# A change to a kernel

A Trainium2 kernel in raw Bass. Each change is traced through the code before it is run; then its result is given, and at the end why.

## The inputs

The reference program's inputs, by name, type and shape:

~~~text
x: float32 [8, 128, 512]
ctx_4096: float32 [8, 128, 512]
mask_Bx1x4096_ff1: float32 [8, 1, 512]
L0_xattn_Wq: float32 [64, 128]
L0_xattn_bq: float32 [64]
L0_xattn_Wk: float32 [64, 128]
L0_xattn_bk: float32 [64]
L0_xattn_Wv: float32 [64, 128]
L0_xattn_bv: float32 [64]
L0_xattn_Wo: float32 [128, 64]
L0_xattn_bo: float32 [128]
L0_ffn_gate_w: float32 [16, 512]
L0_ffn_bias: float32 [16]
L0_ffn_Wg: float32 [16, 256, 512]
L0_ffn_Wu: float32 [16, 256, 512]
L0_ffn_Wd: float32 [16, 512, 256]
L0_ffn_Sg: float32 [256, 512]
L0_ffn_Su: float32 [256, 512]
L0_ffn_Sd: float32 [512, 256]
L1_xattn_Wq: float32 [512, 512]
L1_xattn_bq: float32 [512]
L1_xattn_Wk: float32 [512, 512]
L1_xattn_bk: float32 [512]
L1_ffn_W: float32 [512, 512]
L1_ffn_bias: float32 [512]
L1_ffn_calib_min: float32 [512]
L1_ffn_calib_max: float32 [512]
L2_xattn_Wq: float32 [512, 512]
L2_xattn_Wk: float32 [512, 128]
L2_xattn_Wv: float32 [512, 128]
L2_xattn_Wo: float32 [512, 512]
L2_ffn_A: float32 [8, 16, 512]
L2_ffn_B: float32 [8, 512, 16]
L2_ffn_Wr: float32 [8, 512]
L2_ffn_br: float32 [8]
L3_ffn_gate_w: float32 [512, 8]
L3_ffn_up_w: float32 [512, 1024]
L3_ffn_down_w: float32 [1024, 512]
L3_ffn_fc1_w: float32 [512, 256]
L3_ffn_fc2_w: float32 [256, 512]
L3_ffn_expert_w: float32 [256, 256]
L3_ffn_ln_gamma: float32 [512]
L3_ffn_ln_beta: float32 [512]
~~~

## The kernel

This version passes the check below. Parts that the changes do not touch are left out, as marked.

~~~python
import concourse.bass as bass
from concourse import mybir
from contextlib import ExitStack
F32 = mybir.dt.float32
F32R = mybir.dt.float32r
BF16 = mybir.dt.bfloat16
ALU = mybir.AluOpType
ACT = mybir.ActivationFunctionType
AX = mybir.AxisListType
P = 128
B = 8
D = 512
NC = D // P
T = B * P
HALVES = 2
HB = B // HALVES
HT = HB * P
# ... lines 18 to 20 left out
class Core:
    def __init__(self, nc, ctx, dram):
# ... lines 23 to 29 left out
        self.rs = [ctx.enter_context(nc.sbuf_tensor(f"rstd_{i}", [P, B], F32)) for i in range(2)]
# ... lines 31 to 34 left out
    def sem(self, name):
        self.sems.append(self.nc.alloc_semaphore(name=name))
        return self.sems[-1]
# ... lines 38 to 44 left out
    def mean(self, b):
        return self.mv[1 - self.next][:, b, 0:1]
    def means(self):
        return self.mv[1 - self.next][:, :, 0]
    def rstd(self, b):
        return self.rs[1 - self.next][:, b:b + 1]
# ... lines 51 to 59 left out
class Norm:
    def __init__(self, core, scope, name, stat=None, mv=None, rs=None):
        self.core = core
# ... lines 63 to 81 left out
    def mean(self, b):
        return self.mv[:, b, 0:1]
    def rstd(self, b):
        return self.rs[:, b:b + 1]
# ... lines 86 to 88 left out
    def dve(self, dve, b):
        self.stats(dve, b, self.core.x[:, b, :])
# ... lines 91 to 94 left out
class NormTurned:
    def __init__(self, core, scope, name, hi, lo, bank=0, rows=2):
        self.core, self.hi, self.lo, self.first_bank, self.rows = core, hi, lo, bank, rows
        self.xn = sbuf(core.nc, scope, f"{name}_turn_xn", [P, rows, D])
        self.xn_ready = core.sem(f"{name}_xn_ready")
        self.turned = core.sem(f"{name}_turned")
        self.hi_ready = core.sem(f"{name}_turned_hi_ready")
        self.lo_ready = core.sem(f"{name}_turned_lo_ready")
# ... lines 103 to 106 left out
    def act(self, act, batches=range(B)):
        for b in batches:
            act.wait_ge(self.turned, b + 1)
            act.copy(self.tile(self.hi, b), self.bank(b)).then_inc(self.hi_ready, 1)
    def pe(self, pe, batches=range(B)):
        for b in batches:
            pe.wait_ge(self.xn_ready, b + 1)
            if b >= 2:
                pe.wait_ge(self.lo_ready, b - 1)
            for c in range(NC):
# ... lines 117 to 129 stand in the diff
                self.rest(dve, b)
    def rest(self, dve, b):
        dve.wait_ge(self.hi_ready, b + 1)
        dve.tensor_tensor(self.tile(self.lo, b), self.bank(b), self.tile(self.hi, b).bitcast(F32),
                          ALU.subtract).then_inc(self.lo_ready, 1)
class Weights:
    def __init__(self, core, name, pieces, stage=None):
        self.core, self.name, self.pieces = core, name, pieces
        self.raw, self.early = (core.raw, 2) if stage is None else (stage, 0)
        self.loaded = [core.sem(f"{name}_loaded_{i}") for i in range(2)]
        self.hi_ready = core.sem(f"{name}_w_hi_ready")
        self.lo_ready = core.sem(f"{name}_w_lo_ready")
    def load(self, sp):
        for i, (src, _, _) in enumerate(self.pieces):
            if i >= 2:
                sp.wait_ge(self.lo_ready, i - 1)
            if i >= self.early:
                sp.dma_start(self.raw[:, i % 2, 0:src.shape[1]], src).then_inc(self.loaded[i % 2], 16)
    def prefetch(self, sp, sources=None):
        sp.wait_ge(self.lo_ready, len(self.pieces))
        self.core.prefetch(sp, self.name, sources)
    def split_hi(self, act, pieces=None):
        for i in range(len(self.pieces)) if pieces is None else pieces:
            src, hi, _ = self.pieces[i]
            if i >= self.early:
                act.wait_ge(self.loaded[i % 2], 16 * ((i - self.early) // 2 + 1))
            act.copy(hi, self.raw[:, i % 2, 0:src.shape[1]]).then_inc(self.hi_ready, 1)
    def first_lo(self, dve):
        src, hi, lo = self.pieces[0]
        dve.wait_ge(self.hi_ready, 1)
        dve.tensor_tensor(lo, self.raw[:, 0, 0:src.shape[1]], hi.bitcast(F32),
                          ALU.subtract).then_inc(self.lo_ready, 1)
    def split_lo(self, pool, pieces=None):
        for i in range(len(self.pieces)) if pieces is None else pieces:
            src, hi, lo = self.pieces[i]
            if i == 1:
                pool.wait_ge(self.lo_ready, 1)
            pool.wait_ge(self.hi_ready, i + 1)
            if lo is None:
                if i:
                    pool.wait_ge(self.lo_ready, i)
                pool.sem_inc(self.lo_ready, 1)
            else:
                pool.tensor_tensor(lo, self.raw[:, i % 2, 0:src.shape[1]], hi.bitcast(F32),
                                   ALU.subtract).then_inc(self.lo_ready, 1)
    def subtract(self, dve, pieces):
        for i in pieces:
            src, hi, lo = self.pieces[i]
            dve.wait_ge(self.hi_ready, i + 1)
            dve.wait_ge(self.lo_ready, i)
            dve.tensor_tensor(lo, self.raw[:, i % 2, 0:src.shape[1]], hi.bitcast(F32),
                              ALU.subtract).then_inc(self.lo_ready, 1)
    def wait(self, pe, i):
        pe.wait_ge(self.lo_ready, i + 1)
# ... lines 184 to 199 left out
def l0_attention(core):
    nc, dram, ps = core.nc, core.dram, core.psum
    scale = float(A0_DH) ** -0.5
    with ExitStack() as lay:
# ... lines 204 to 216 left out
        with ExitStack() as part:
# ... lines 218 to 220 left out
            xn = sbuf(nc, part, "a0_xn", [P, 2, D])
# ... lines 222 to 235 left out
            xn_ready = core.sem("a0_xn_ready")
# ... lines 237 to 280 left out
            with nc.Block(no_gpsimd_drain=True) as block:
# ... lines 282 to 305 left out
                def _(pool):
# ... lines 307 to 324 left out
                    for b in range(B):
# ... lines 326 to 332 left out
                        for g in range(A0_GROUPS):
# ... lines 334 to 337 left out
                            pool.tensor_tensor(k[:, u % 2, :], kf[:, u % 2, :],
                                               k_hi[:, u % 2, :].bitcast(F32),
                                               ALU.subtract).then_inc(k_ready, 1)
                    ahead.pool(pool)
                @block.scalar
                def _(act):
                    act.wait_ge(first_loaded, 16)
                    act.copy(cols[:, :], first_cols).then_inc(cols_ready, 1)
# ... lines 346 to 367 left out
                    def take_out(u):
# ... lines 369 to 371 left out
                        act.copy(osb[:, u % 2, :], ps[:, V_BANK, :]).then_inc(o_ready, 1)
# ... lines 373 to 395 left out
                def _(dve):
                    def normalise(b):
                        dve.wait_ge(first.rstd_ready, b + 1)
                        if b >= 2:
                            dve.wait_ge(proj_done, A0_GROUPS * (b - 1))
                        dve.tensor_scalar(xn[:, b % 2, :], core.x[:, b, :], core.mean(b),
                                          core.rstd(b), ALU.subtract, ALU.mult).then_inc(xn_ready, 1)
                    def stack(u):
# ... lines 404 to 418 left out
                        dve.scalar_tensor_tensor(out=q[:, u % 2, :], in0=ps[:, Q_BANK, :],
                                                 scalar=cols[:, C_BQ + g:C_BQ + g + 1],
                                                 in1=q_lo[:, :].bitcast(F32), op0=ALU.add,
                                                 op1=ALU.subtract).then_inc(q_ready, 1)
# ... lines 423 to 461 left out
                    normalise(0)
# ... lines 463 to 469 left out
                    normalise(1)
# ... lines 471 to 476 left out
                    for u in range(UNITS + 1):
# ... lines 478 to 486 left out
                        if u % 2 == 0 and u // 2 + 2 < B:
                            normalise(u // 2 + 2)
# ... lines 489 to 505 left out
                def _(pe):
                    def project(u):
                        b, g = divmod(u, A0_GROUPS)
                        pe.wait_ge(xn_ready, b + 1)
# ... lines 510 to 638 left out
    core.next = 1 - core.next
    norm = Ahead(core, scope, f"{name}_second")
    core.next = 1 - core.next
    return norm
def l0_ffn(core):
    nc, dram, ps = core.nc, core.dram, core.psum
    with ExitStack() as lay:
        hi = sbuf(nc, lay, "f0_xn_hi", [P, NC, T], F32R)
        lo = sbuf(nc, lay, "f0_xn_lo", [P, NC, T], F32R)
        turned = NormTurned(core, lay, "f0", hi, lo, bank=4, rows=B)
# ... lines 649 to 660 left out
        before = sbuf(nc, lay, "f0_before", [P, 2 * P], BF16)
# ... lines 662 to 729 left out
        gate_hi_ready, gate_lo_ready = core.sem("f0_gate_hi_ready"), core.sem("f0_gate_lo_ready")
# ... lines 731 to 786 left out
        a_xn_ready, a_turned, a_xt_ready = (core.sem(f"a1_{n}") for n in ("xn_ready", "turned", "xt_ready"))
# ... lines 788 to 793 left out
        XT_BANK, JOB_BANK, S_BANK, ET_BANK, A_BANK = 0, 2, 4, 5, 6
        def a_keys(half, m):
            return turned.xn[:, (B - 1 if half == 0 else HB - 1) - m, :]
        with nc.Block(no_gpsimd_drain=True) as block:
            @block.sync
            def _(sp):
# ... lines 800 to 803 left out
                for b in range(B):
                    sp.wait_ge(turned.xn_ready, b + 1)
                    sp.dma_start(dram["f0_xn_rows"][b * P:(b + 1) * P, :], turned.xn[:, b, :])\
                      .then_inc(rows_stored, 16)
                sp.dma_start(dram["f0_xn_rows"][T:T + P, :], turned.xn[:, 0, :]).then_inc(rows_stored, 16)
# ... lines 809 to 875 left out
            def _(act):
                def job(j):
# ... lines 878 to 883 left out
                    if j == 0:
                        act.copy(flat_dn(dn_hi), dn).then_inc(dn_hi_ready, 1)
                    act.wait_ge(z_ready, j + 1)
                    act.copy(z_hi[:, ic, cols], z[:, j % 2, :]).then_inc(z_hi_ready, 1)
# ... lines 888 to 906 left out
                def tile_y(t):
# ... lines 908 to 910 left out
                    act.copy(t_y[:, t % F0_BUFS, :], ps[:, TY_BANK + t % 2, :]).then_inc(t_y_ready, 1)
                def take_joined(c):
                    act.wait_ge(a_joined_done, c + 1)
                    act.copy(a_joined[:, c, :], ps[:, c, :]).then_inc(a_joined_ready, 1)
                def take_keys(n):
# ... lines 916 to 918 left out
                    if m == NC:
                        ins = act.activation(a_row[:, half * HT:(half + 1) * HT], ps[0:1, bank, :], ACT.Identity,
                                             bias=a_vec[0:1, 2 * NC:], scale=1.0)
                    else:
# ... lines 923 to 925 left out
                        ins = act.activation(a_keys(half, m), ps[:, bank, :], ACT.Identity,
                                             bias=a_vec[:, NC + m:NC + m + 1], scale=a_scale)
                    ins.then_inc(a_keys_ready, 1)
# ... lines 929 to 940 left out
                def take_turned(b):
# ... lines 942 to 944 left out
                    act.copy(a_et[:, b % 2, :], ps[:, ET_BANK, 0:P]).then_inc(a_et_ready, 1)
                turned.act(act, range(0, 2))
                act.copy(flat(gu_hi), gu).then_inc(gu_hi_ready, 1)
                act.wait_ge(loaded, 64)
                act.copy(gate_hi[:, :, :], gate[:, :, :]).then_inc(gate_hi_ready, 1)
                turned.act(act, range(2, B))
                for h in range(HALVES):
                    act.wait_ge(logits_done, h + 1)
                    act.copy(logit[:, h * HT:(h + 1) * HT], ps[0:F0_E, LOGITS - h, :]).then_inc(logit_ready, 1)
# ... lines 954 to 987 left out
            def _(pool):
# ... lines 989 to 991 left out
                pool.tensor_tensor(flat(gu_lo), gu, flat(gu_hi).bitcast(F32), ALU.subtract).then_inc(gu_lo_ready, 1)
                for j in range(F0_JOBS):
                    ic, cols = job_place(j)
                    pool.wait_ge(z_hi_ready, j + 1)
                    pool.tensor_tensor(z_lo[:, ic, cols], z[:, j % 2, :], z_hi[:, ic, cols].bitcast(F32),
                                       ALU.subtract).then_inc(z_lo_ready, 1)
                    if j == 0:
                        pool.wait_ge(dn_hi_ready, 1)
                        pool.tensor_tensor(flat_dn(dn_lo), dn, flat_dn(dn_hi).bitcast(F32),
                                           ALU.subtract).then_inc(dn_lo_ready, 1)
# ... lines 1002 to 1033 left out
            def _(dve):
# ... lines 1035 to 1050 left out
                def choose():
# ... lines 1052 to 1054 left out
                    for b in range(B):
                        ins = dve.max(top[:, b, :], score[:, b, :])
                    after(ins)
                    for b in range(B):
                        ins = dve.max_index(top_at[:, b, :], top[:, b, :], score[:, b, :])
# ... lines 1060 to 1111 left out
                def send(b):
# ... lines 1113 to 1119 left out
                    for k in range(F0_TOPK):
                        ins = dve.tensor_scalar(sent[:, b * F0_TOPK + k, 1, :], at_tile[:, b * F0_TOPK + k, :],
                                                float(b * F0_TOPK + k - F0_PICKS), None, ALU.mult)
                    ins.then_inc(sent_ready, 1)
# ... lines 1124 to 1136 left out
                def tile_gu_lo(t):
                    i = dve.value_load(buffer[0:1, t:t + 1], min_val=0, max_val=F0_BUFS - 1)
                    dve.wait_ge(t_gu_hi_ready, t + 1)
                    dve.tensor_tensor(t_gu_lo[t % 2], t_gu[:, bass.ds(i, 1), :, :].rearrange("p i c n -> p (i c n)"),
                                      t_gu_hi[t % 2].bitcast(F32), ALU.subtract).then_inc(t_gu_lo_ready, 1)
                def tile_x_lo(t):
                    dve.wait_ge(t_x_hi_ready, t + 1)
                    dve.tensor_tensor(t_x_lo[:, t % 2, :, :],
                                      ps[:, X_BANK + t % 2, :].rearrange("p (c s) -> p c s", c=NC),
                                      t_x_hi[:, t % 2, :, :].bitcast(F32), ALU.subtract).then_inc(t_x_lo_ready, 1)
# ... lines 1147 to 1165 left out
                def rows(b):
# ... lines 1167 to 1171 left out
                    dve.tensor_scalar(a_xn[:, b % A_XN, :], core.x[:, b, :], ahead.mean(b), ahead.rstd(b),
                                      ALU.subtract, ALU.mult).then_inc(a_xn_ready, 1)
# ... lines 1174 to 1283 left out
            def _(pe):
# ... lines 1285 to 1380 left out
                def join(c, d):
                    if d == 0:
                        pe.wait_ge(a_w_loaded[0], 16)
                        pe.wait_ge(a_w_loaded[1], 16)
                        pe.wait_ge(z_ready, F0_JOBS if c >= 2 else F0_JOBS - 1)
                    mm = pe.matmul(ps[:, c, :], a_wk[:, d, c * P:(c + 1) * P], a_wq[:, d, :],
                                   start=d == 0, stop=d == NC - 1)
                    if d == NC - 1:
                        mm.then_inc(a_joined_done, 1)
# ... lines 1390 to 1485 left out
        core.next = 1 - core.next
def chunked(w):
    return w.rearrange("p c n -> p (c n)")
# ... lines 1489 to 1513 left out
def l1_ffn_l2_project(core, scratch, q_st, k_st, v):
    nc, dram, ps = core.nc, core.dram, core.psum
    xn, xr, wide, row_scale, wt, xq, xt = scratch
    with ExitStack() as part:
# ... lines 1518 to 1543 left out
        pieces = [(dram["a2_wkv"], w_hi[:, 0:A2_RAW], w_lo[:, 0:A2_RAW]),
# ... lines 1545 to 1553 left out
        weights = Weights(core, "a2", pieces, stage)
# ... lines 1555 to 1573 left out
        xn_ready, turned = core.sem("a2_xn_ready"), core.sem("a2_turned")
        hi_ready, lo_ready = core.sem("a2_hi_ready"), core.sem("a2_lo_ready")
# ... lines 1576 to 1587 left out
        with nc.Block(no_gpsimd_drain=True) as block:
# ... lines 1589 to 1637 left out
            def _(act):
# ... lines 1639 to 1647 left out
                def take_x(b):
# ... lines 1649 to 1651 left out
                    act.copy(xt[:, b % 2, :, :], turned_x()).then_inc(xt_ready, 1)
# ... lines 1653 to 1657 left out
                def turned_hi(b):
# ... lines 1659 to 1663 left out
                    act.copy(columns(hi, b), turned_bank(b)).then_inc(hi_ready, 1)
                def part_of(n):
# ... lines 1666 to 1668 left out
                    act.copy(part_hi[:, n % 2, :], ps[:, PROJ_BANK + n % 2, :]).then_inc(part_hi_ready, 1)
# ... lines 1670 to 1675 left out
                def query_stacks(n):
                    for i in (0, 2):
                        act.wait_ge(stack_done, 4 * n + i + 1)
                        act.copy(stack_tile(n, i), ps[:, STACK_BANK, :]).then_inc(even_ready, 1)
# ... lines 1680 to 1687 left out
                for c in range(NC):
                    act.wait_ge(w_turned, c + 1)
                    act.copy(wt[:, c, :].rearrange("p (m n) -> p m n", m=NC), turned_w(c)).then_inc(wt_ready, 1)
# ... lines 1691 to 1694 left out
                act.copy(row_scale[:, :], ps[:, Y_BANK, :]).then_inc(rs_ready, 1)
# ... lines 1696 to 1734 left out
            def _(dve):
# ... lines 1736 to 1741 left out
                def spread_scales():
                    dve.wait_ge(wide_ones, 1)
                    for m in range(NC):
                        ins = dve.tensor_scalar(wide[:, m, :], wide[:, m, :], rs[:, m:m + 1], None, ALU.mult)
                    ins.then_inc(wide_ready, 1)
                def clip(b):
# ... lines 1748 to 1751 left out
                    dve.tensor_tensor(xn[:, b, :], xn[:, b, :], high, ALU.min).then_inc(clipped, 1)
                def bounds(b):
                    dve.wait_ge(clipped, b + 1)
                    dve.tensor_reduce(mn[:, b:b + 1], xn[:, b, :], AX.X, ALU.min)
                    ins = dve.tensor_reduce(mxm[:, b:b + 1], xn[:, b, :], AX.X, ALU.max)
# ... lines 1757 to 1784 left out
                def normalise(b):
                    dve.wait_ge(ahead.rstd_ready, b + 1)
                    if b >= 2:
                        dve.wait_ge(turned, b - 1)
                    dve.tensor_scalar(turn_xn[:, b % 2, :], core.x[:, b, :], ahead.mean(b), ahead.rstd(b),
                                      ALU.subtract, ALU.mult).then_inc(xn_ready, 1)
                def turned_lo(b):
                    dve.wait_ge(hi_ready, b + 1)
                    dve.tensor_tensor(columns(lo, b), turned_bank(b), columns(hi, b).bitcast(F32),
                                      ALU.subtract).then_inc(lo_ready, 1)
                def part_of(n):
                    dve.wait_ge(part_hi_ready, n + 1)
                    dve.tensor_tensor(part_lo[:, n % 2, :], ps[:, PROJ_BANK + n % 2, :],
                                      part_hi[:, n % 2, :].bitcast(F32), ALU.subtract).then_inc(part_lo_ready, 1)
# ... lines 1799 to 1843 left out
            def _(pe):
# ... lines 1845 to 1862 left out
                def turn(b):
                    pe.wait_ge(xn_ready, b + 1)
                    if b < 2:
                        pe.wait_ge(v_ready, b + 1)
                    else:
                        pe.wait_ge(lo_ready, b - 1)
# ... lines 1869 to 1872 left out
                def project(n):
# ... lines 1874 to 1878 left out
                    else:
                        weights.wait(pe, WQB)
                        pe.wait_ge(lo_ready, HB * (half + 1))
# ... lines 1882 to 1952 left out
def l2_attend(core, q_st, k_st, v):
    nc, dram, ps = core.nc, core.dram, core.psum
    scale = float(A2_DH) ** -0.5
    with ExitStack() as part:
# ... lines 1957 to 1966 left out
        pieces = [(wo[0], chunked(wo_hi[:, 0:2, :]), chunked(wo_lo[:, 0:2, :])),
                  (wo[1], chunked(wo_hi[:, 2:, :]), chunked(wo_lo[:, 2:, :]))]
        weights = Weights(core, "a2o", pieces)
# ... lines 1970 to 1987 left out
        with nc.Block(no_gpsimd_drain=True) as block:
# ... lines 1989 to 1997 left out
            def _(act):
                def take_out(u):
# ... lines 2000 to 2002 left out
                    act.copy(osb[:, u % 2, :], ps[:, O_BANK + u % 2, :]).then_inc(o_ready, 1)
# ... lines 2004 to 2166 left out
def l2_ffn_l3_attention(core):
    nc, dram, ps = core.nc, core.dram, core.psum
    with ExitStack() as lay:
        hi = sbuf(nc, lay, "f2_xn_hi", [P, NC, T], F32R)
        lo = sbuf(nc, lay, "f2_xn_lo", [P, NC, T], F32R)
        turned = NormTurned(core, lay, "f2", hi, lo)
# ... lines 2173 to 2185 left out
        weights = Weights(core, "f2", [(dram["f2_a"], chunked(a_hi[:, :, :]), chunked(a_lo[:, :, :])),
                                       (dram["f2_b"], b_hi[:, :], b_lo[:, :])])
# ... lines 2188 to 2197 left out
        LOW_BANK, G_BANK, WEIGHT_BANK, LOW_Y_BANK = 2, 4, 6, 0
# ... lines 2199 to 2206 left out
        xn = sbuf(nc, lay, "a3_xn", [P, 2, D])
# ... lines 2208 to 2212 left out
        rstd = sbuf(nc, lay, "a3_scaled_rstd", [P, B])
# ... lines 2214 to 2217 left out
        xn_ready, q_hi_ready, q_lo_ready = (core.sem(f"a3_{n}") for n in ("xn_ready", "q_hi_ready", "q_lo_ready"))
# ... lines 2219 to 2233 left out
        with nc.Block(no_gpsimd_drain=True) as block:
            @block.sync
            def _(sp):
                sp.dma_start(br[:, :], dram["f2_br"]).then_inc(br_loaded, 16)
                sp.wait_ge(weights.lo_ready, len(weights.pieces))
                for h in range(HALVES):
                    sp.dma_start(core.raw[:, h, :], dram["ctx_rows"][h]).then_inc(ctx_loaded[h], 16)
                for h in range(HALVES):
                    sp.dma_start(chunked(v[h][:, :, :]), dram["ctx_turned"][h]).then_inc(v_loaded[h], 16)
# ... lines 2243 to 2245 left out
            def _(pool):
                def middle_scale(b):
                    middle.scale(pool, b)
                    pool.wait_ge(middle.rstd_ready, b + 1)
                    pool.tensor_tensor(rstd[:, b:b + 1], middle.rstd(b), scales[:, :], ALU.mult)\
                        .then_inc(rstd_scaled, 1)
                def query_lo(b):
# ... lines 2253 to 2255 left out
                    pool.tensor_tensor(q_lo[:, b % 2, :], xn[:, b % 2, :], q_hi[:, b % 2, :].bitcast(F32),
                                       ALU.subtract).then_inc(q_lo_ready, 1)
# ... lines 2258 to 2272 left out
            def _(act):
                def take_low(h):
                    act.wait_ge(low_done, h + 1)
                    act.copy(low[:, rows_of(h)], ps[:, LOW_BANK + h, :]).then_inc(low_ready, 1)
                def take_logit(h):
                    act.wait_ge(logits_done, h + 1)
                    act.activation(logit[:, rows_of(h)], ps[0:F2_H, G_BANK + h, :], ACT.Identity,
                                   bias=br[:, 0:1], scale=1.0).then_inc(logit_ready, 1)
                def query_hi(b):
                    act.wait_ge(xn_ready, b + 1)
                    if b >= 2:
                        act.wait_ge(scores_done, NC * (b - 1))
                    act.copy(q_hi[:, b % 2, :], xn[:, b % 2, :]).then_inc(q_hi_ready, 1)
                def ctx_hi(h):
                    act.wait_ge(ctx_loaded[h], 16)
                    act.copy(chunked(c_hi[:, h * HB:(h + 1) * HB, :]), core.raw[:, h, :]).then_inc(ctx_hi_ready, 1)
# ... lines 2289 to 2295 left out
                def take_turned(j):
# ... lines 2297 to 2299 left out
                    act.copy(columns(et, j), turned_bank(j)).then_inc(et_ready, 1)
                weights.split_hi(act, [0])
                turned.act(act, range(0, HB))
                weights.split_hi(act, [1])
# ... lines 2304 to 2313 left out
                for h in range(HALVES):
                    act.wait_ge(lt_ready, h + 1)
                    act.copy(lt_hi[:, rows_of(h)], lt[:, rows_of(h)]).then_inc(lt_hi_ready, 1)
# ... lines 2317 to 2325 left out
            def _(dve):
# ... lines 2327 to 2340 left out
                def query(b):
# ... lines 2342 to 2344 left out
                    dve.tensor_scalar(xn[:, b % 2, :], core.x[:, b, :], middle.mean(b), rstd[:, b:b + 1],
                                      ALU.subtract, ALU.mult).then_inc(xn_ready, 1)
                def first_query_lo():
                    dve.wait_ge(q_hi_ready, 1)
                    dve.tensor_tensor(q_lo[:, 0, :], xn[:, 0, :], q_hi[:, 0, :].bitcast(F32), ALU.subtract)\
                       .then_inc(q_lo_ready, 1)
                def ctx_lo(u):
# ... lines 2352 to 2354 left out
                    dve.tensor_tensor(chunked(c_lo[:, batches, :]),
                                      core.raw[:, h, part * PER_UNIT * D:(part + 1) * PER_UNIT * D],
                                      chunked(c_hi[:, batches, :]).bitcast(F32), ALU.subtract).then_inc(ctx_lo_ready, 1)
                def times_low(h):
                    dve.wait_ge(low_ready, h + 1)
                    dve.wait_ge(wide_turned, h + 1)
                    dve.tensor_tensor(lt[:, rows_of(h)], low[:, rows_of(h)], ps[:, G_BANK + h, :],
                                      ALU.mult).then_inc(lt_ready, 1)
                def low_rest(h):
                    dve.wait_ge(lt_hi_ready, h + 1)
                    dve.tensor_tensor(lt_lo[:, rows_of(h)], lt[:, rows_of(h)], lt_hi[:, rows_of(h)].bitcast(F32),
                                      ALU.subtract).then_inc(lt_lo_ready, 1)
# ... lines 2367 to 2386 left out
                weights.subtract(dve, [1])
# ... lines 2388 to 2391 left out
                dve.tensor_tensor(weight[:, :, :], by_row(), by_batch(col), ALU.subtract)\
# ... lines 2393 to 2432 left out
            def _(pe):
                def product(out, cols, h, chunks=range(NC)):
                    for c in chunks:
# ... lines 2436 to 2438 left out
                def logits(h):
                    pe.wait_ge(turned.lo_ready, HB * (h + 1))
                    product(ps[0:F2_H, G_BANK + h, :], slice(F2_HR, F2_N), h).then_inc(logits_done, 1)
                def lower(h, chunks=range(NC)):
                    mm = product(ps[:, LOW_BANK + h, :], slice(0, F2_HR), h, chunks)
                    if NC - 1 in chunks:
# ... lines 2445 to 2471 left out
                def attend(b, chunks):
# ... lines 2473 to 2478 left out
                    for m in chunks:
                        mm = pe.matmul(ps[:, Y_BANK + b % 2, :], v[h][:, m, i * P:(i + 1) * P],
                                       et[:, b % 2, m, :], start=m == 0, stop=m == NC - 1)
                    if NC - 1 in chunks:
# ... lines 2483 to 2497 left out
                for h in range(HALVES):
                    pe.wait_ge(wide_ready, h + 1)
                    for i in range(HB):
                        mm = pe.transpose(ps[:, G_BANK + h, i * P:(i + 1) * P],
# ... lines 2502 to 2520 left out
        core.next = 1 - core.next
F3_INT, F3_LAT, F3_E = 1024, 256, 8
F3_IC, F3_LC = F3_INT // P, F3_LAT // P
F3_FIRST = F3_LC * (D + F3_LAT) + NC * F3_E
def l3_ffn(core):
    nc, dram, ps = core.nc, core.dram, core.psum
    with ExitStack() as lay:
        hi = sbuf(nc, lay, "f3_xn_hi", [P, NC, T], F32R)
        lo = sbuf(nc, lay, "f3_xn_lo", [P, NC, T], F32R)
        turned = NormTurned(core, lay, "f3", hi, lo)
        def pair(name, shape):
            return (sbuf(nc, lay, f"f3_{name}_hi", shape, F32R), sbuf(nc, lay, f"f3_{name}_lo", shape, F32R))
        UP_N = 2 * P
        up, down = pair("up", [P, F3_INT // UP_N, NC * UP_N]), pair("down", [P, F3_IC, D])
        joined, fc2 = pair("joined", [P, NC, F3_LAT]), pair("fc2", [P, F3_LC, D])
        gate = pair("gate", [P, NC, F3_E])
        routed = pair("routed", [P, HALVES * F3_LC, HT])
# ... lines 2538 to 2540 left out
        fc1_turned = core.raw[:, 0, 0:F3_LC * D].rearrange("p (c h) -> p c h", c=F3_LC)
        expert = core.raw[:, 0, F3_LC * D:F3_LC * (D + F3_LAT)].rearrange("p (c m) -> p c m", c=F3_LC)
        gate_raw = core.raw[:, 0, F3_LC * (D + F3_LAT):F3_FIRST].rearrange("p (c e) -> p c e", c=NC)
        gamma, beta = core.raw[:, 0, RAW // 2:RAW // 2 + D], core.raw[:, 1, RAW // 2:RAW // 2 + D]
        side = core.raw[:, 0, RAW - D:]
        both = turned.xn
        top = sbuf(nc, lay, "f3_top", [P, B, F3_E])
        rw = sbuf(nc, lay, "f3_rw", [P, B])
        logit = turned.xn[0:F3_E, :, :].rearrange("p i n -> p (i n)")
        norm = Norm(core, lay, "f3o")
        def piece(name, parts, a, b):
            n = parts[0].shape[2]
            return (dram[name][:, a * n:b * n], chunked(parts[0][:, a:b, :]), chunked(parts[1][:, a:b, :]))
        pieces = [(dram["f3_first"], chunked(joined[0][:, :, :]), chunked(joined[1][:, :, :]))]
        pieces += [piece("f3_up", up, i, i + 1) for i in range(F3_INT // UP_N)]
        pieces += [piece("f3_fc2", fc2, 0, F3_LC)]
        pieces += [piece("f3_down", down, c, c + 2) for c in range(0, F3_IC, 2)]
        JOINED, UP, FC2 = 0, 1, 1 + F3_INT // UP_N
        LAST_UP, LAST = FC2 - 1, len(pieces) - 1
        weights = Weights(core, "f3", pieces)
# ... lines 2561 to 2567 stand in the diff
        def is_late(n):
            return jobs[n][1:] == ("up", F3_IC - 1)
# ... lines 2570 to 2576 stand in the diff
        job_done = core.sem("f3_job_done")
        hi_ready, lo_ready = core.sem("f3_hi_ready"), core.sem("f3_lo_ready")
        relu_ready, square_ready = core.sem("f3_relu_ready"), core.sem("f3_square_ready")
        h_hi_ready, h_lo_ready, late_lo_ready = (core.sem(f"f3_{n}") for n in
                                                 ("h_hi_ready", "h_lo_ready", "late_lo_ready"))
        side_done, side_ready = core.sem("f3_side_done"), core.sem("f3_side_ready")
        main_done, both_ready = core.sem("f3_main_done"), core.sem("f3_both_ready")
        gain_ready, shifted = core.sem("f3_gain_ready"), core.sem("f3_shifted")
        x_ready, stored = core.sem("f3_x_ready"), core.sem("f3_stored")
        SIDE_BANK, JOB_BANK, G_BANK, MAIN_BANK = 0, 2, 4, 6
        with nc.Block() as block:
            @block.sync
            def _(sp):
                weights.load(sp)
                sp.wait_ge(weights.lo_ready, len(pieces) - 1)
                sp.dma_start(gamma, dram["f3_gamma"]).then_inc(cols_loaded, 16)
                sp.dma_start(beta, dram["f3_beta"]).then_inc(cols_loaded, 16)
                for b in range(B):
                    sp.wait_ge(x_ready, b + 1)
                    sp.dma_start(dram["out"][b], core.x[:, b, :]).then_inc(stored, 16)
# ... lines 2597 to 2603 stand in the diff
                    pool.wait_ge(h_hi_ready, i + 1)
                    pool.tensor_tensor(h[1][:, jobs[n][2], :], square[:, i % 2, :],
                                       h[0][:, jobs[n][2], :].bitcast(F32), ALU.subtract).then_inc(h_lo_ready, 1)
                for half in range(HALVES):
                    for n in range(half * PER_HALF, (half + 1) * PER_HALF):
                        if n in SPLIT_AT:
                            weights.split_lo(pool, [FC2 + n - SPLIT_AT[0]])
                        if jobs[n][1] == "up" and not is_late(n):
                            square_lo(n)
                    if half == 0:
                        pool.wait_ge(cols_loaded, 32)
                        for b in range(B):
                            pool.wait_ge(turned.xn_ready, b + 1)
# ... lines 2617 to 2621 left out
            def _(act):
                def evacuate(n):
                    half, kind, m = jobs[n]
                    if kind == "joined":
                        act.wait_ge(job_done, n + 1)
                        act.copy(routed[0][:, half * F3_LC + m, :], ps[:, JOB_BANK + n % 2, :]).then_inc(hi_ready, 1)
# ... lines 2628 to 2634 left out
                        act.wait_ge(relu_ready, i + 1)
                        if half:
                            act.wait_ge(main_done, HB)
                        act.activation(h[0][:, m, :], relu[:, i % 2, :], ACT.Square).then_inc(h_hi_ready, 1)
                def take_side(b):
                    act.wait_ge(side_done, b + 1)
                    act.wait_ge(rw_ready, 1)
                    if b >= 1:
# ... lines 2643 to 2663 stand in the diff
                            for i in range(HALVES):
                                act.wait_ge(logits_done, i + 1)
                                act.copy(logit[:, i * HT:(i + 1) * HT], ps[0:F3_E, G_BANK + i, :])\
                                   .then_inc(logit_ready, 1)
                        n += 1
                    for b in range(half * HB, (half + 1) * HB):
                        take_side(b)
            @block.vector
            def _(dve):
                def evacuate(n):
                    half, kind, m = jobs[n]
                    if kind == "joined":
                        dve.wait_ge(hi_ready, before(n, "joined") + 1)
                        dve.tensor_tensor(routed[1][:, half * F3_LC + m, :], ps[:, JOB_BANK + n % 2, :],
                                          routed[0][:, half * F3_LC + m, :].bitcast(F32), ALU.subtract)\
                           .then_inc(lo_ready, 1)
                    else:
                        i = before(n, "up")
                        dve.wait_ge(relu_ready, i + 1)
                        if i >= 2:
                            dve.wait_ge(h_lo_ready, on_pool(n - 1 if jobs[n - 1][1] == "up" else n - F3_LC - 1))
                        dve.tensor_tensor(square[:, i % 2, :], relu[:, i % 2, :], relu[:, i % 2, :], ALU.mult)\
                           .then_inc(square_ready, 1)
                        if is_late(n):
                            dve.wait_ge(square_ready, i + 1)
                            dve.wait_ge(h_hi_ready, i + 1)
                            dve.tensor_tensor(h[1][:, m, :], square[:, i % 2, :], h[0][:, m, :].bitcast(F32),
                                              ALU.subtract).then_inc(late_lo_ready, 1)
                def add_side(b):
# ... lines 2693 to 2699 left out
                    dve.scalar_tensor_tensor(out=both[:, b % 2, :], in0=both[:, b % 2, :], scalar=norm.mean(b),
                                             in1=gamma, op0=ALU.subtract, op1=ALU.mult).then_inc(gain_ready, 1)
# ... lines 2702 to 2704 left out
                    dve.scalar_tensor_tensor(out=core.x[:, b, :], in0=both[:, b % 2, :], scalar=norm.rstd(b),
                                             in1=core.x[:, b, :], op0=ALU.mult, op1=ALU.add).then_inc(x_ready, 1)
                def routing():
                    dve.wait_ge(logits_turned, 1)
                    for b in range(B):
                        ins = dve.max(top[:, b, :], ps[:, G_BANK, b * F3_E:(b + 1) * F3_E])
                    ins.then_inc(top_ready, 1)
                    dve.wait_ge(top_ready, 1)
                    dve.tensor_tensor(rw[:, :], top[:, :, 0], top[:, :, 1], ALU.add).then_inc(rw_ready, 1)
                turned.dve(dve, range(0, 2))
# ... lines 2715 to 2732 stand in the diff
                        dve.wait_ge(cols_loaded, 32)
                    for b in range(half * HB, (half + 1) * HB):
# ... lines 2735 to 2747 stand in the diff
                        if jobs[n - 2][1] == "joined":
                            pe.wait_ge(lo_ready, before(n - 2, "joined") + 1)
                        else:
                            pe.wait_ge(relu_ready, before(n - 2, "up") + 1)
                    rows = slice(half * HT, (half + 1) * HT)
                    for c in range(NC):
                        if kind == "up":
                            stat = [u[:, m * P // UP_N, c * UP_N + m * P % UP_N:][:, 0:P] for u in up]
                        else:
                            stat = [part[:, c, m * P:(m + 1) * P] for part in joined]
# ... lines 2758 to 2760 left out
                def side_product(b):
                    half, i = divmod(b, HB)
                    pe.wait_ge(lo_ready, F3_LC * (half + 1))
# ... lines 2764 to 2766 left out
                    for c in range(F3_LC):
                        mm = matmul_split(pe, ps[:, SIDE_BANK + b % 2, :], routed[0][:, half * F3_LC + c, rows],
                                          routed[1][:, half * F3_LC + c, rows], fc2[0][:, c, :], fc2[1][:, c, :],
                                          c == 0, c == F3_LC - 1)
# ... lines 2771 to 2789 left out
                def logits():
                    pe.wait_ge(gate_lo_ready, 1)
                    for half in range(HALVES):
                        rows = slice(half * HT, (half + 1) * HT)
                        for c in range(NC):
                            mm = matmul_split(pe, ps[0:F3_E, G_BANK + half, :], gate[0][:, c, :], gate[1][:, c, :],
                                              hi[:, c, rows], lo[:, c, rows], c == 0, c == NC - 1)
                        mm.then_inc(logits_done, 1)
                def turn_logits():
                    pe.wait_ge(logit_ready, HALVES)
                    for b in range(B):
                        mm = pe.transpose(ps[:, G_BANK, b * F3_E:(b + 1) * F3_E],
# ... lines 2802 to 2818 stand in the diff
                    product(n)
                turn_logits()
                weights.wait(pe, LAST)
                outputs(0)
                for n in range(PER_HALF + F3_LC, 2 * PER_HALF):
                    product(n)
                outputs(1)
def more_layouts(a, out, np):
# ... lines 2827 to 2890 left out
        core = Core(nc, ctx, dram)
# ... lines 2892 to 2944 left out
~~~

## The check

Each version is built for the chip and then run in the instruction-level simulator with its race detector on. The run must end, and the outputs must be finite and agree with the reference within bounds. A version can fail by a data race, a semaphore race, a deadlock, NaN or inf, wrong values, a read of memory that it has not written, or a refusal by the build. The simulator fills memory that was never written with NaN and refuses most reads of bytes that still belong to an earlier tile.

## Change 1, to the kernel above

~~~diff
--- before.py
+++ after.py
@@ -117,13 +117,14 @@
                 mm = pe.transpose(self.core.psum[:, self.first_bank + b % 2, c * P:(c + 1) * P],
                                   self.xn[:, b % self.rows, c * P:(c + 1) * P], self.core.ident[:, :])
             mm.then_inc(self.turned, 1)
+    def normalise(self, dve, b):
+        if b >= self.rows:
+            dve.wait_ge(self.turned, b - self.rows + 1)
+        dve.tensor_scalar(self.xn[:, b % self.rows, :], self.core.x[:, b, :], self.core.mean(b),
+                          self.core.rstd(b), ALU.subtract, ALU.mult).then_inc(self.xn_ready, 1)
     def dve(self, dve, batches=range(B)):
         for b in batches:
-            if b >= self.rows:
-                dve.wait_ge(self.turned, b - self.rows + 1)
-            dve.tensor_scalar(self.xn[:, b % self.rows, :], self.core.x[:, b, :], self.core.mean(b),
-                              self.core.rstd(b), ALU.subtract, ALU.mult)\
-               .then_inc(self.xn_ready, 1)
+            self.normalise(dve, b)
             if b >= 1:
                 self.rest(dve, b - 1)
             if b == B - 1:
@@ -2561,7 +2562,7 @@
         order = [("joined", m) for m in range(F3_LC)] + [("up", m) for m in range(F3_IC)]
         jobs = [(half, kind, m) for half in range(HALVES) for kind, m in order]
         PER_HALF = len(order)
-        SPLIT_AT = range(F3_LC, F3_LC + len(pieces) - FC2)
+        SPLIT_AT = range(F3_LC + 3, F3_LC + 3 + len(pieces) - FC2)
         UNTIL = (PER_HALF + F3_LC, 2 * PER_HALF)
         def before(n, kind):
             return sum(k == kind for _, k, _ in jobs[:n])
@@ -2570,7 +2571,7 @@
         def on_pool(n):
             return sum(k == "up" and m < F3_IC - 1 for _, k, m in jobs[:n])
         cols_loaded = core.sem("f3_cols_loaded")
-        product_done = core.sem("f3_product_done")
+        product_done, joined_hi_ready = core.sem("f3_product_done"), core.sem("f3_joined_hi_ready")
         gate_hi_ready, gate_lo_ready = core.sem("f3_gate_hi_ready"), core.sem("f3_gate_lo_ready")
         logits_done, top_ready, rw_ready = (core.sem(f"f3_{n}") for n in ("logits_done", "top_ready", "rw_ready"))
         logit_ready, logits_turned = core.sem("f3_logit_ready"), core.sem("f3_logits_turned")
@@ -2597,7 +2598,7 @@
                 sp.wait_ge(stored, 16 * B)
             @block.gpsimd
             def _(pool):
-                weights.split_lo(pool, range(UP, LAST_UP + 1))
+                pool.wait_ge(weights.lo_ready, FC2)
                 def square_lo(n):
                     i = before(n, "up")
                     pool.wait_ge(square_ready, i + 1)
@@ -2643,21 +2644,23 @@
                         act.wait_ge(both_ready, b)
                     act.mul(side, ps[:, SIDE_BANK + b % 2, :], rw[:, b:b + 1]).then_inc(side_ready, 1)
                 act.copy(gate[0][:, :, :], gate_raw).then_inc(gate_hi_ready, 1)
-                turned.act(act, range(0, 2))
-                act.wait_ge(product_done, 1)
-                act.copy(chunked(joined[0][:, :, :]),
-                         ps[:, G_BANK:G_BANK + 2, :].rearrange("p k n -> p (k n)")).then_inc(weights.hi_ready, 1)
-                turned.act(act, range(2, HB))
+                turned.act(act, range(0, HB))
+                for i in range(2):
+                    act.wait_ge(product_done, i + 1)
+                    act.copy(chunked(joined[0][:, 2 * i:2 * i + 2, :]), ps[:, G_BANK + i, :])\
+                       .then_inc(joined_hi_ready, 1)
+                act.wait_ge(joined_hi_ready, 2)
+                act.sem_inc(weights.hi_ready, 1)
+                turned.act(act, [HB])
                 weights.split_hi(act, [UP])
                 n = 0
                 for half in range(HALVES):
                     while n < UNTIL[half]:
                         evacuate(n)
-                        if n == F3_LC - 1:
-                            for b in range(HB, B):
-                                turned.act(act, [b])
-                                if UP + b - HB + 1 <= LAST_UP:
-                                    weights.split_hi(act, [UP + b - HB + 1])
+                        if UP + n + 1 <= LAST_UP:
+                            weights.split_hi(act, [UP + n + 1])
+                        if F3_LC <= n < F3_LC + HB - 1:
+                            turned.act(act, [HB + 1 + n - F3_LC])
                         if n in SPLIT_AT:
                             weights.split_hi(act, [FC2 + n - SPLIT_AT[0]])
                         if n == PER_HALF - 3:
@@ -2715,18 +2718,25 @@
                 dve.wait_ge(gate_hi_ready, 1)
                 dve.tensor_tensor(gate[1][:, :, :], gate_raw, gate[0][:, :, :].bitcast(F32),
                                   ALU.subtract).then_inc(gate_lo_ready, 1)
-                dve.wait_ge(gate_lo_ready, 1)
-                dve.wait_ge(weights.hi_ready, 1)
-                dve.tensor_tensor(chunked(joined[1][:, :, :]),
-                                  ps[:, G_BANK:G_BANK + 2, :].rearrange("p k n -> p (k n)"),
-                                  chunked(joined[0][:, :, :]).bitcast(F32), ALU.subtract).then_inc(weights.lo_ready, 1)
                 turned.dve(dve, range(2, HB + 1))
+                for i in range(2):
+                    dve.wait_ge(joined_hi_ready, i + 1)
+                    ins = dve.tensor_tensor(chunked(joined[1][:, 2 * i:2 * i + 2, :]), ps[:, G_BANK + i, :],
+                                            chunked(joined[0][:, 2 * i:2 * i + 2, :]).bitcast(F32), ALU.subtract)
+                ins.then_inc(weights.lo_ready, 1)
+                turned.normalise(dve, HB + 1)
+                turned.rest(dve, HB)
+                weights.subtract(dve, [UP])
                 n = 0
                 for half in range(HALVES):
                     while n < UNTIL[half]:
                         evacuate(n)
-                        if n == F3_LC - 1:
-                            turned.dve(dve, range(HB + 1, B))
+                        if UP + n + 1 <= LAST_UP:
+                            weights.subtract(dve, [UP + n + 1])
+                        if F3_LC <= n < F3_LC + HB - 1:
+                            if n < F3_LC + HB - 2:
+                                turned.normalise(dve, HB + 2 + n - F3_LC)
+                            turned.rest(dve, HB + 1 + n - F3_LC)
                         n += 1
                     if half == 0:
                         routing()
@@ -2735,13 +2745,14 @@
                         add_side(b)
             @block.tensor
             def _(pe):
-                def join():
-                    for m in range(NC):
+                def join(chunks):
+                    for m in chunks:
                         for c in range(F3_LC):
                             mm = pe.matmul(ps[:, G_BANK + m // 2, m % 2 * F3_LAT:(m % 2 + 1) * F3_LAT],
                                            fc1_turned[:, c, m * P:(m + 1) * P], expert[:, c, :],
                                            start=c == 0, stop=c == F3_LC - 1)
-                    mm.then_inc(product_done, 1)
+                    if chunks[-1] % 2:
+                        mm.then_inc(product_done, 1)
                 def product(n):
                     half, kind, m = jobs[n]
                     if n >= 2:
@@ -2802,17 +2813,22 @@
                                           logit[:, b * P:(b + 1) * P], core.ident[0:F3_E, 0:F3_E])
                     mm.then_inc(logits_turned, 1)
                 turned.pe(pe, range(0, 2))
-                join()
-                turned.pe(pe, range(2, HB))
+                join([0, 1])
+                turned.pe(pe, [2])
+                join([2])
+                turned.pe(pe, [3])
+                join([3])
+                turned.pe(pe, [HB])
                 weights.wait(pe, JOINED)
                 pe.wait_ge(turned.lo_ready, HB)
                 for n in range(F3_LC):
                     product(n)
-                turned.pe(pe, range(HB, B))
                 for n in range(F3_LC, PER_HALF):
                     weights.wait(pe, UP + jobs[n][2] * P // UP_N)
                     product(n)
-                    if n == F3_LC:
+                    if n < F3_LC + HB - 1:
+                        turned.pe(pe, [HB + 1 + n - F3_LC])
+                    if n == F3_LC + HB:
                         pe.wait_ge(turned.lo_ready, B)
                         logits()
                 for n in range(PER_HALF, PER_HALF + F3_LC):
~~~

### Trace

1. The hunks in order.
   - `NormTurned.normalise` is cut out of `dve`.
   - `SPLIT_AT` moves by 3.
   - A semaphore `joined_hi_ready` is added.
   - Pool's `split_lo` of the up pieces becomes `wait_ge(weights.lo_ready, FC2)`.
   - ACT splits `joined` hi per bank (G_BANK 4, 5), adds a `sem_inc` on `weights.hi_ready`, and interleaves turns and up splits with the jobs.
   - DVE drops `wait_ge(gate_lo_ready, 1)`, takes the joined rest per bank, and takes over the up rests.
   - PE splits `join` and interleaves the turns.

2. Constants: NC=4, HB=4, F3_LC=2, F3_IC=8. Pieces: JOINED 0, UP 1..4, FC2=5, down 6..9, so 10 in all. PER_HALF=10, `UNTIL` = (12, 20), and `SPLIT_AT` goes from 2..6 to 5..9. Jobs 0, 1 are joined; 2..9 are up.

3. The extracted `normalise` keeps the same wait, `self.turned` at `b - rows + 1`, and the same increment. For f0 with `rows=B` it never waits. Callers of `dve` over a whole range see the same sequence, with `rest(B-1)` still at the end. That hunk is neutral.

4. Does DVE cover every batch once? `turned.dve` 0..1 gives normalise 0, 1 and rest 0. Range 2..4 gives normalise 2, 3, 4 and rests 1, 2, 3. Then come normalise(5) and rest(4). In the loop n=2 gives normalise(6), rest(5); n=3 gives normalise(7), rest(6); n=4 gives rest(7). All eight of each, in order. ACT: 0..3, then 4, then 5, 6, 7 at n=2, 3, 4. PE: 0, 1, 2, 3, 4, then 5, 6, 7 after products 2, 3, 4. The counts agree.

5. Are `join` and its readers ordered? `join([0, 1])` fills bank 4 and `chunks[-1]` = 1 is odd, so `product_done` = 1. `join([2])` gives no increment; `join([3])` gives 2, after all of bank 5. ACT copies bank 4 after 1 and bank 5 after 2, while PE is on another bank. DVE reads each bank only after `joined_hi_ready`, when ACT's read of that bank is over. The start flag of m=1 clears bits in bank 4 when m=0 is already complete, and nothing more is added to m=0. `2 * i:2 * i + 2` by 256 columns is 512, one bank. PE returns to bank 4 in `logits`, after `weights.wait(pe, JOINED)`. No bank conflict is left here.

6. What did the removed `dve.wait_ge(gate_lo_ready, 1)` protect? The gate rest reads `gate_raw` in raw slot 0, from column 1536 on, and SP loads piece 2 into columns 0 to 1023 of that slot once `lo_ready` reaches 1, so the two share no bytes. That increment now hangs on the second joined subtraction, several DVE operations later. The Trainium skill's PSUM page says that VectorE's queue is strict FIFO, and its VectorE page says that the next operation does not start until the pipe is empty, except one that is not held, which starts earlier. Its warning concerns an unfenced read after write; here the read is long consumed. The code relies on this in `routing`, where only the last `dve.max` increments `top_ready`. `gate[1]` is read by PE behind `gate_lo_ready`, which still increments. ACT's gate copy is covered by DVE's wait on `gate_hi_ready`, and PE's reads of slot 0 by `product_done` 2. The slot is free when piece 2 lands.

7. Likewise only the second subtraction increments `lo_ready`, yet PE reads both halves of `joined[1]`. The same FIFO covers the first. For `joined[0]`, PE reaches it through DVE's `joined_hi_ready` 2.

8. Can the increments of `weights.hi_ready` or `lo_ready` be confused? ACT waits `joined_hi_ready` ≥ 2 before `sem_inc`; the skill warns that sequencer increments do not wait for completion, and this wait supplies it. Then ACT's copies raise it to 2..10 in piece order. `lo_ready`: DVE 1, then `subtract` for 1..4 each waits `lo_ready` ≥ i. Pool adds nothing until ≥ 5, then raises 6..10. One writer at a time.

9. Do loads and splits meet? Piece i loads at `lo_ready` ≥ i-1. ACT splits UP (early, no wait), then pieces 2, 3, 4 after jobs 0, 1, 2. Piece 2 needs lo 1 (done), piece 3 needs lo 2, and DVE's `subtract(dve, [UP])` stands before its loop. Piece 4 needs lo 3, from DVE at n=0; its wait is `loaded[0]` ≥ 32, its second load. Piece 5 at n=5 needs lo 4; piece 6 needs lo 5; piece 7 at n=7 needs lo 6 from Pool's split at its n=5; piece 9 at n=9 needs lo 8 from Pool n=8. Each producer stands earlier.

10. Is there a cycle at the start? PE turn 3 needs turned lo 2, rest(1), before normalise(3) on DVE. PE turn 4 needs xn 5 and lo 3; DVE normalise(4) needs turned 3. DVE joined work needs `product_done` 2, which PE issues before turn 4; ACT does it before turn 4 too. normalise(5) needs turned 4, and rest(4) needs ACT's turn 4. PE's `turned.lo_ready` ≥ 4 needs rest(3), before all that. It flows.

11. And in the loop? Product 2 needs lo 2. DVE n=2: square, subtract piece 4 (ACT n=2), normalise(6) with turned ≥ 5 already met, and rest(5) from PE turn 5, after product 2. PE turn 6 needs xn 7 and lo 5: both met after DVE n=2. Turn 7 needs normalise(7) at DVE n=3 and lo 6. Product 4 needs piece 2's rest, product 6 piece 3's, product 8 piece 4's; all exist by n=2. At n=6 `turned.lo_ready` 8 comes from DVE n=4, and ACT's logit copy at n=7 follows it.

12. Does Pool's initial wait stall DVE? `lo_ready` 5 comes at DVE n=2. The first dependence on `square_lo` is DVE n=4 (`on_pool(3)` = 1), later. At n=5 Pool splits FC2 first, which ACT feeds after job 5; DVE's job 7 needs four h rests, including job 5's. Job 5 on ACT does not need job 7 in the printed lines; part of the relu evacuation is left out. SP's `len(pieces) - 1` and PE's LAST are met from Pool n=8 and 9.

13. The reuse of `turned.xn` as `logit` comes after `logits_done`, which follows turned lo 8, so the last normalise and transpose are over. SIDE banks 0, 1 are used after that too.

14. Operands: ACT and DVE read PSUM, Pool touches none, and `sem_inc` is also used on Pool. The riskiest change is the dropped gate wait: piece 2 shares no bytes with `gate_raw`, and the FIFO order of VectorE puts the gate rest before `lo_ready` 1. No fault stands, so a pass is forecast, with the hidden relu lines as the remainder of doubt.

Verdict before the run: it passes the check (chance of passing: 86 in 100).

### Result

The version passed the check. It also gave the right result on a Trainium2 chip.

## Why change 1 passed

A near version deadlocked:

~~~text
DeadlockException: Deadlock detected!
simulate(): machine quiescent with 11 timeline(s) still parked — deadlock:
  Core 0: DVE waits for ACT, ACT waits for PE, PE waits for DVE.
  Core 0: DVE is stuck at I-14969 (TensorTensor, kernel.py:2688): f3_relu_ready (Sem125) is 1 and must be >= 2. ACT I-14784 (Activation, kernel.py:2634) would add 1, but ACT is stuck at it; 14 more instructions would add to it.
  Core 0: ACT is stuck at I-14784 (Activation, kernel.py:2634): f3_job_done (Sem122) is 3 and must be >= 4. PE I-15267 (Matmult, kernel.py:188) would add 1, but comes 37 instructions after I-15229, where PE is stuck; 16 more instructions would add to it.
[cut]
~~~

From that version to this one:

~~~diff
--- before.py
+++ after.py
@@ -2829,5 +2829,5 @@
                     if n < F3_LC + HB - 1:
                         turned.pe(pe, [HB + 1 + n - F3_LC])
-                    if n == F3_LC:
+                    if n == F3_LC + HB:
                         pe.wait_ge(turned.lo_ready, B)
                         logits()
~~~

The place most likely to break is the wait for all eight turned batches before the logits. Change 1 spreads those batches over the jobs: PE turns 5, 6 and 7 after products 2, 3 and 4, and DVE runs `rest(5)`, `rest(6)` and `rest(7)` after its own evacuations 2, 3 and 4. So `pe.wait_ge(turned.lo_ready, B)` needs products 3 and 4 first. `if n == F3_LC + HB:` puts it after product 6, when PE has issued every product and turn that those rests need.

The near version kept `if n == F3_LC:`, which is n = 2. PE then waits for 8 before product 3. DVE has done rests 0 to 5, so the count is 6, and it sits in job 3: `f3_relu_ready` is 1 and must be 2. ACT needs `f3_job_done` 4 and finds 3, because product 3 comes after PE's wait. That is the printed cycle of DVE, ACT and PE. PE's own wait is cut from the message; it is likely this one.

In the kernel before the change the early wait was safe: PE ran `turned.pe(pe, range(HB, B))` before product 2, and DVE finished its turned work at job 1. The rule comes from the code: in-order queues and the printed waits.

The trace in hindsight. The forecast was right. Step 11 decided it: "At n=6 `turned.lo_ready` 8 comes from DVE n=4", which is before PE's wait after product 6. The trace did not try an earlier place for that wait.

Step 9 is false in "lo 8 from Pool n=8": piece 7's rest makes `weights.lo_ready` 8, and Pool issues it at n=7; n=8 makes 9. The producer still stands earlier than piece 9's split at n=9, so the conclusion holds.

Step 12 rested partly on the left-out relu evacuation, and the run settles that doubt for this version. Steps 6 and 7, on dropping the gate wait and on a single increment for two subtractions, agree with the passing run and the right result on the chip.

To carry over. When a change spreads producers of a semaphore over later loop trips, recount at which trip each increment is issued, and check that a full-count wait on another engine stands after every product those trips depend on.
